# A change to a kernel

A Trainium2 kernel in raw Bass. Each change is traced through the code before it is run; then its result is given, and at the end why.

## The kernel

This version passes the check below. Parts that the changes do not touch are left out, as marked.

~~~python
import math
from contextlib import ExitStack
import concourse.bass as bass
from concourse import mybir
F32 = mybir.dt.float32
BF16 = mybir.dt.bfloat16
I32 = mybir.dt.int32
ALU = mybir.AluOpType
ACT = mybir.ActivationFunctionType
AX = mybir.AxisListType
ds = bass.ds
P = 128
B, S, D = 2, 2048, 256
T = B * S
NT = T // P
KD = D // P
H, HS = 16, 16
# ... lines 18 to 22 left out
CH = 512
TPC = CH // P
NC = T // CH
CPB = S // CH
QT = S // P
HG = 4
NG = B * H // HG
GPB = NG // B
GR = HG * HS
AG = D + E
QPART = (0, 0, 1, 0, 2, 1)
KPART = (0, 1, 0, 2, 0, 1)
ROWS = len(QPART) * HS
FULL = ROWS + 3
MASKED = -1e30
# ... lines 38 to 55 left out
DEEP = 3
class Chain:
    def __init__(self, eng, sem):
        self.eng, self.sem, self.base, self.turn, self.n = eng, sem, 0, 0, 0
    def enter(self, turn):
        self.base, self.n, self.turn = self.base + self.n, 0, turn
    def leave(self, turns, per):
        assert self.n == per, (self.n, per)
        self.base, self.turn, self.n = self.base + turns * per, 0, 0
    def mark(self, ins):
        ins.then_inc(self.sem, 1)
        self.n += 1
        return self.base + self.turn + self.n
    def link(self, ins):
        self.eng.wait_ge(self.sem, self.mark(ins))
# ... lines 71 to 74 left out
MRING = 4
def max_units():
    out = []
    for qc in range(CPB):
        units = [("max", h, t, k0, min(CH, P * (t + 1) - k0)) for h in range(HG)
                 for t in range(TPC * qc, TPC * (qc + 1)) for k0 in range(0, P * (t + 1), CH)]
# ... lines 81 to 84 left out
EU = [(h, qc, kt, max(0, kt * P - qc * CH))
      for qc in range(CPB) for kt in range(TPC * (qc + 1)) for h in range(HG)]
MU = max_units()
NM, NE = len(MU), len(EU)
STEPS = NE // HG
# ... lines 90 to 93 left out
LAST_STEP = [max(n // HG for n in range(NE) if EU[n][1] == qc) for qc in range(CPB)]
def period_plan(with_exp, with_max):
    out, m, late = [], 0, []
    for n in range(NE if with_exp else 0):
        out.append(("score", n))
        if n % HG == HG - 1 and n > HG:
            step = n // HG - 1
# ... lines 101 to 119 left out
KEYS_STEP = max(n // HG for n in range(NE) if EU[n][2] < QT // 2)
# ... lines 121 to 125 left out
def job_table():
# ... lines 127 to 137 left out
    number, bank, before, last = {}, {}, {}, {}
    for i, (job, b) in enumerate(out):
        number[job], bank[job], before[job] = i, b, last.get(b, -1) + 1
        last[b] = i
    return number, bank, before
JOB, BANK, BEFORE = job_table()
HRING, ARING, AHEAD, XRING, BEHIND = 4, 6, 3, 3, 2
LOGEXP = "natural_log_exp_and_others"
TURN = 6 * math.log(2.0)
def build(nc, x, aw, ab, pw, pb, ln_g, ln_b, abel_w, abel_b, gate_w, gate_b, experts, b2, gens, gens_t,
          mix_w, mix_b, in_wt, conv_w, conv_b, xp_wt, dt_wt, dt_b, a_log, dd, out_wt, tern_wt, alpha, tern_b, out):
    with ExitStack() as ctx:
        ctx.enter_context(nc.allow_non_contiguous_dma(reason="vectors of a few hundred elements"))
        def sb(name, shape, dt=F32, at=ctx):
            return at.enter_context(nc.sbuf_tensor(name, shape, dt))
        def sem(name):
            return ctx.enter_context(nc.semaphore(name))
        def dram(name, shape, dt=F32):
            return nc.dram_tensor(name, shape, dt, kind="Internal").ap()
        def row(t):
            return t.rearrange("(a n) -> a n", a=1)
        def cols(t):
            return t.rearrange("(k p) -> p k", p=P)
        def rows(t):
            return t.rearrange("(t p) d -> p t d", p=P)
        def fat(t):
            return t.rearrange("(k p) n -> p k n", p=P)
        qk_d = dram("qk_parts", [3, 2, NG * GR, S], BF16)
        v_d = dram("v_rows", [T, D])
        xr_d = dram("residual_rows", [T, D])
        ab_d = dram("abel_rows", [T, D])
        at_d = dram("attn_rows", [T, D])
        max_d = dram("max_rows", [CPB, 3, HG * CH], BF16)
        x1_d = dram("x1_rows", [T, D])
        x2_d = dram("x2_rows", [T, D])
        xs_d = dram("expert_in", [NBLK * BR, D])
        ys_d = dram("expert_out", [NBLK * BR, YW])
        x1T_d = dram("x1_columns", [P, KD, T])
        dt_d = dram("step_rows", [2, KI, 2, 4, 8, 2, CH])
        ps = ctx.enter_context(nc.psum_tensor("ps", [P, 8, 512], F32))
        idf = sb("idf", [P, P])
        inw = sb("inw", [P, KD, 2 * INNER])
        cw = sb("cw", [P, KI, TAPS])
        cb = sb("cb", [P, KI])
        xpw = sb("xpw", [P, KI, NX])
        dtw = sb("dtw", [2 * NS + RANK, INNER])
        dtb = sb("dtb", [P, KI])
        A = sb("A", [P, KI, NS])
        Dv = sb("Dv", [P, KI])
# ... lines 187 to 193 stand in the diff
        wt = sb("wt", [P, TOPK, NT], at=m0)
        eid = sb("eid", [P, NBLK], at=m0)
        eidi = sb("eidi", [P, NBLK], I32, at=m0)
        adot = sb("adot", [P, NT], at=m0)
        rwb = sb("rwb", [P, D], at=m0)
        rot = sb("rot", [P, KD, D], at=m0)
        tbb = sb("tbb", [P, 1, D], at=m0)
        alph = sb("alph", [P, 1], at=m0)
        tw = sb("tw", [P, KD, D], at=m0)
        mixb = sb("mixb", [P, 1], at=m0)
        mixw = sb("mixw", [P, 2, D], at=m0)
        wpj = sb("wpj", [P, KD, D], at=m0)
        m1 = ExitStack()
        ga = sb("ga", [P, NROT, KD, D], at=m1)
        gt = sb("gt", [P, NROT, KD, D], at=m1)
        gb = sb("gb", [P, NROT, KD, D], at=m1)
        er = sb("er", [P, NROT, KD, D], at=m1)
        et = sb("et", [P, NROT, KD, D], at=m1)
        kid = sb("kid", [P, TAYLOR, KD, D], BF16, at=m1)
        nrm = sb("nrm", [P, 8], at=m1)
        nri = sb("nri", [P, 8], I32, at=m1)
        X1 = sb("X1", [P, NT // 2, D], at=m1)
        XN1 = sb("XN1", [P, NT // 2, D], at=m1)
        XN0 = sb("XN0", [P, NT // 2, D], at=m1)
        X0 = sb("X0", [P, NT // 2, D], at=m1)
        st = sb("st", [P, NT, 6], at=m1)
        sm = sb("sm", [P, 12, NT], at=m1)
        wqkv = sb("wqkv", [P, KD, 3 * D], at=m1)
        bqk = sb("bqk", [P, 4], at=m1)
        bvb = sb("bvb", [P, 1, D], at=m1)
        bpj = sb("bpj", [P, 1, D], at=m1)
        wag = sb("wag", [P, KD, AG], at=m1)
        bag = sb("bag", [96, 2, AG], at=m1)
        bag3 = sb("bag3", [96, AG], BF16, at=m1)
        ones_b = sb("ones_b", [96, P], BF16, at=m1)
        x2h = sb("x2h", [P, TPC, D], at=m1)
        xTc = sb("xTc", [P, KD, CH], at=m1)
        x2c = sb("x2c", [P, KD, CH], at=m1)
        qf = sb("qf", [P, 2, CH], at=m1)
        qr = sb("qr", [P, CH], at=m1)
        q3 = sb("q3", [P, 4, 3, CH], BF16, at=m1)
        Vc = sb("Vc", [P, TPC, D], at=m1)
        ABc = sb("ABc", [P, TPC, D], at=m1)
        lgt = sb("lgt", [P, NT, E], at=m1)
        X, XN = (X0, X1), (XN0, XN1)
        abm = et[:, 0:2, :, :].rearrange("p g k n -> p (g k) n")
        rwp, rwd, rwc = gt[:, 0, :, :], gt[:, 1, :, 0:P], gt[:, 2, 0, 0:KD]
        top = sb("top", [P, 6, NT, E], at=m1)
        tri = sb("tri", [P, P], at=m1)
        onet = sb("onet", [P, NT], at=m1)
        run = sb("run", [P, E, NT], at=m1)
        blk = sb("blk", [P, NBLK], at=m1)
        blki = sb("blki", [P, NBLK], I32, at=m1)
        ex = sb("ex", [P, 6, E], at=m1)
        exi = sb("exi", [P, 2, E], I32, at=m1)
        sl = sb("sl", [P, TOPK, NT], at=m1)
        m1.close()
        mw = ExitStack()
        we = sb("we", [P, WRING, EW], at=mw)
        b2b = sb("b2b", [P, WRING, D], at=mw)
        xg = sb("xg", [P, 2, TB, D], at=mw)
        m2 = ExitStack()
        x2g = sb("x2g", [P, TPC, D], at=m2)
        sidx = sb("sidx", [P, TPC, TOPK], I32, at=m2)
# ... lines 258 to 264 stand in the diff
        zero = sb("zero", [P, 1, D], at=m2)
        sb("gap", [P, 1056], at=m2)
        qk0 = sb("qk0", [P, 2, HG, S], BF16, at=m2)
        qk1 = sb("qk1", [P, 2, HG, S], BF16, at=m2)
        vg = sb("vg", [P, 2, QT, HG, 32], at=m2)
        vl = sb("vl", [P, QT, GR], at=m2)
        Pt = sb("Pt", [P, PRING, CH], at=m2)
        qs, ks = [[t[:, w, :, :] for t in (qk0, qk1)] for w in range(2)]
        m2.close()
        m4 = ExitStack()
        sb("gap4", [P, 2048], at=m4)
        xgT = sb("xgT", [P, KD, BR], at=m4)
        hT = sb("hT", [P, KF, BR], at=m4)
        yb = sb("yb", [P, 2, TB, YW], at=m4)
        yp = sb("yp", [P, D], at=m4)
        m4.close()
        w1 = we[:, :, 0:KD * DF].rearrange("p w (k f) -> p w k f", k=KD)
        w2 = we[:, :, KD * DF:KD * DF + KF * D].rearrange("p w (k n) -> p w k n", k=KF)
        b1 = we[:, :, EW - KF:EW]
        mw.close()
        m3 = ExitStack()
        yg = sb("yg", [P, DEEP, TPC, TOPK, YW], at=m3)
        inx = sb("inx", [P, DEEP, 3, TPC, D], at=m3)
        atT = sb("atT", [P, KD, CH], at=m3)
        mot = sb("mot", [P, 2, TPC, D], at=m3)
        moT = sb("moT", [P, KD, CH], at=m3)
        gz = sb("gz", [P, 2, TOPK, TPC], at=m3)
        ge = sb("ge", [P, 2, TPC], at=m3)
        gw = sb("gw", [P, 2, TOPK, TPC], at=m3)
        gm = sb("gm", [P, 2, TPC], at=m3)
        x1c = sb("x1c", [P, TPC, D], at=m3)
        x1s = sb("x1s", [P, TPC, 6], at=m3)
        x1v = sb("x1v", [P, TPC, 2], at=m3)
        x1e = sb("x1e", [P, TPC], at=m3)
        x1l = sb("x1l", [P, TPC], at=m3)
        x1r = sb("x1r", [P, TPC], at=m3)
        x1q = sb("x1q", [P, TPC], at=m3)
        x1n = sb("x1n", [P, TPC, D], at=m3)
        x1T = sb("x1T", [P, KD, CH], at=m3)
        x1o = sb("x1o", [P, 2, TPC, D], at=m3)
        tq = sb("tq", [P, KD, D], at=m3)
        tsum = sb("tsum", [P, 8], at=m3)
        m3.close()
        m0.close()
# ... lines 309 to 351 left out
        s_full, s_free = sem("s_full"), sem("s_free")
# ... lines 353 to 372 left out
        dtr_base = [16 * 2 * len(QPART) * NG // 2] * 4 + [16 * NG] * 2
# ... lines 374 to 383 left out
        def _(sp):
# ... lines 385 to 408 left out
            def load_stack(g, par, w, part):
                half = slice(part * (S // 2), (part + 1) * (S // 2))
                for c in range(len(QPART)):
                    src = qk_d[(QPART, KPART)[w][c], w, ds(g * GR, GR), half].rearrange("(h d) t -> d h t", h=HG)
                    sp.dma_start((qs, ks)[w][par][c * HS:(c + 1) * HS, :, half], src).then_inc(s_qk[par][part], 16)
# ... lines 414 to 423 left out
            def store_projected(b, c, n):
# ... lines 425 to 434 left out
                sp.dma_start(rows(xr_d)[:, ds(n * TPC, TPC), :], X[b][:, ds(c * TPC, TPC), :]).then_inc(s_xrd, 16)
            with sp.Fori(0, CPB) as c:
# ... lines 437 to 455 left out
            def store_max(g, par, qc):
# ... lines 457 to 459 left out
                sp.dma_start(qs[par][ROWS:FULL, :, qc * CH:(qc + 1) * CH],
                             max_d[qc].rearrange("a (h n) -> a h n", h=HG)).then_inc(s_mrow[qc], 16)
# ... lines 462 to 466 left out
            def period(g, par, plan, base, more, stack):
# ... lines 468 to 472 left out
                for r, u in enumerate(steps):
# ... lines 474 to 476 left out
                    if not more and r == len(steps) - 1:
                        sp.wait_ge(s_sent, NG + 1)
# ... lines 479 to 482 left out
                    if u[0] == "back":
                        sp.wait_ge(s_free, base + (r + 1))
# ... lines 485 to 514 left out
            with sp.Fori(0, NG // 2 - 1) as i:
# ... lines 516 to 518 left out
            period(NG - 2, 0, FULL_PLAN, NM + (NG - 2) * NR, True, False)
            period(NG - 1, 1, LAST_PLAN, NM + (NG - 1) * NR, False, False)
# ... lines 521 to 534 left out
            sp.wait_ge(s_aod, 16 * (NG * CPB + 1))
# ... lines 536 to 616 left out
        def _(pool):
# ... lines 618 to 621 left out
            po.mark(pool.memset(idb[:, :], 0.0))
            po.mark(pool.memset(mask_q[:, :], 0.0))
# ... lines 624 to 626 left out
            for m in (idf, idb):
                pool.affine_select(out=m[:, :], in_=m[:, :], compare_op=ALU.not_equal, fill=1.0, base=0,
                                   pattern=[[-1, P]], channel_multiplier=1).then_inc(s_const, 1)
            pool.affine_select(out=mask_q[:, :], in_=mask_q[:, :], compare_op=ALU.is_ge, fill=MASKED, base=0,
# ... lines 631 to 642 left out
            for n in range(NC):
                own = slice(n % CPB * TPC, (n % CPB + 1) * TPC)
                xr = X[n // CPB][:, own, :]
                pool.wait_ge(s_x2h, n + 1)
                po.link(pool.tensor_tensor(xr, xr, XN[n // CPB][:, own, :], ALU.add))
# ... lines 648 to 654 left out
            for par in range(2):
                pool.memset(ks[par][ROWS:FULL, :, :], 1.0).then_inc(s_stack, 1)
# ... lines 657 to 659 left out
            def spread(g, par):
                pool.wait_ge(s_vl, (g + 1) * 16)
                alone(pool)
                pool.tensor_copy(vg[:, par, :, :, 0:HS], vl[:, :, :].rearrange("p t (h d) -> p t h d", h=HG)).then_inc(s_vg, 1)
            def scatter(c):
                pool.wait_ge(s_x2g, c * 16 + 16)
                alone(pool)
                po.link(pool.tensor_copy(sidx[:, :, :], slot[:, ds(c * TPC, TPC), :]))
# ... lines 668 to 686 left out
            with pool.Fori(0, NG // 2 - 1) as i:
                po.enter(i * 2)
# ... lines 689 to 695 left out
                po.leave(NG // 2 - 1, 2)
            triangles(NG - 2, range(CPB - 1))
            pool.wait_ge(s_pv, (NG - 2) * STEPS + 2)
            spread(NG - 1, 1)
            scatter(NG - 2)
            triangles(NG - 2, (CPB - 1,))
            triangles(NG - 1, range(CPB - 1))
            scatter(NG - 1)
            triangles(NG - 1, (CPB - 1,))
            stage_end(pool, 2)
            stage_end(pool, 3)
            def gather(c):
                for t in range(TPC):
                    for k in range(TOPK):
                        i = c * TPC + t
                        pool.indirect_dma_start(yg[:, c % DEEP, t, k, :], None, ys_d[:, :],
                                                bass.IndirectOffsetOnAxis(ap=slot[:, i, k:k + 1], axis=0)).then_inc(s_yg[c % DEEP], 16)
# ... lines 713 to 805 left out
        def _(act):
            ac = Chain(act, c_act)
            def deviation(h, k):
                own = slice(h * (NT // 2), (h + 1) * (NT // 2))
                act.wait_ge(s_var, 3 * h + k + 1)
                act.activation(sm[:, 6 * k + 3, own], sm[:, 6 * k + 2, own], ACT.Sqrt).then_inc(s_std, 1)
# ... lines 812 to 816 left out
            def abel_gate(n):
                act.wait_ge(s_abm, n + 1)
                for t in range(TPC):
                    i = n * TPC + t
                    ins = act.activation(abm[:, t, :], abm[:, t, :], ACT.Copy, accum_out=adot[:, i:i + 1])
                ins.then_inc(s_adot, 1)
            def first_norm(n):
                act.wait_ge(s_var, 3 * (n // CPB) + 2)
                for t in range(TPC):
                    i = n * TPC + t
                    j = i % (NT // 2)
                    ins = act.activation(XN[n // CPB][:, j, :], X[n // CPB][:, j, :], ACT.Identity, bias=sm[:, 5, i:i + 1], scale=sm[:, 4, i:i + 1])
                ins.then_inc(s_xn, 1)
            def second_norm(n):
# ... lines 831 to 834 left out
                for t in range(TPC):
                    i = n * TPC + t
                    ins = act.activation(x2h[:, t, :], XN[n // CPB][:, i % (NT // 2), :], ACT.Copy, scale=sm[:, 10, i:i + 1])
                ins.then_inc(s_x2h, 1)
            first_norm(0)
            second_norm(0)
            for n in range(NC):
# ... lines 842 to 862 left out
                if n == 2:
                    act.wait_ge(s_nrm, 3)
                    act.activation(gb[:, :, :, :], gt[:, :, :, :], ACT.Copy, scale=nrm[:, 1:2]).then_inc(s_scaled, 1)
                    act.activation(er[:, :, :, :], ga[:, :, :, :], ACT.Copy, scale=nrm[:, 1:2]).then_inc(s_scaled, 1)
            abel_gate(NC - 1)
            def horner(k):
                for g in range(NROT):
                    act.wait_ge(s_hor, (TAYLOR - k) * NROT + g + 1)
                    act.activation(er[:, g, :, :], ps[:, 4 + g, :].rearrange("p (k n) -> p k n", k=KD), ACT.Copy,
                                   scale=1.0 / k).then_inc(s_hev, 1)
# ... lines 873 to 881 left out
                act.wait_ge(s_mir, i * NROT + (g + 1))
                act.activation(et[:, g, :, :], ps[:, 4 + g, :].rearrange("p (k n) -> p k n", k=KD), ACT.Copy).then_inc(s_mie, 1)
            def squared(i, g):
                act.wait_ge(s_sqp, i * NROT + (g + 1))
                act.activation(er[:, g, :, :], ps[:, 4 + g, :].rearrange("p (k n) -> p k n", k=KD), ACT.Copy).then_inc(s_sqe, 1)
            def turned_and_squared(i):
                for g in range(NROT):
                    turned(i, g)
                for g in range(NROT):
                    squared(i, g)
            for i in range(TWICE):
                turned_and_squared(i)
            more = act.value_load(nri[0:1, 1:2], min_val=1, max_val=200)
            with act.Fori(0, more) as i:
                turned_and_squared(i + TWICE)
            turned(more + TWICE, 0)
            act.wait_ge(s_fin, 1)
            act.activation(gb[:, 0, :, :], ps[:, 6, :].rearrange("p (k n) -> p k n", k=KD), ACT.Copy).then_inc(s_fev, 1)
            act.wait_ge(s_fin, 2)
            act.activation(rot[:, :, :], ps[:, 7, :].rearrange("p (k n) -> p k n", k=KD), ACT.Copy).then_inc(s_fev, 1)
            act.wait_ge(s_rw, KD + 1)
            act.activation(rwb[:, :], ps[:, 5, 0:D], ACT.Copy).then_inc(s_rw, 1)
            act.sem_inc(s_exp, NE)
            act.sem_inc(s_oT, 1)
            def evict(g, qc, base, plan):
                act.wait_ge(s_pv, g * STEPS + (LAST_STEP[qc] + 1 + 2))
                before = [r for r, u in enumerate(ring_of(plan)) if u == ("back", qc - 1)]
                act.wait_ge(s_full, base + (before[0] + 1 if before else 0))
                act.activation(oT[:, :], ps[:, 7, :], ACT.Copy).then_inc(s_oT, 1)
            def exps(g, base, plan):
                for n, (h, qc, kt, q0) in enumerate(EU):
                    if n % HG == 0:
                        act.wait_ge(s_pv, g * STEPS + (n // HG + 1))
                    act.wait_ge(s_score, g * NE + (n + 1))
                    act.activation(Pt[:, n % PRING, q0:CH], ps[:, 4 + n % SRING, q0:CH], ACT.Exp, scale=SCALE).then_inc(s_exp, 1)
# ... lines 917 to 923 stand in the diff
            def columns(i, k):
                act.wait_ge(s_tp, 2 * i + k + 1)
                act.activation(xgT[:, k, :], ps[:, 5 + k, 0:BR], ACT.Identity,
                               bias=lng[:, 1, k:k + 1], scale=lng[:, 0, k:k + 1]).then_inc(s_xgT, 1)
            def gelu(i, f):
                act.wait_ge(s_hid, i * KF + f + 1)
                act.activation(hT[:, f, :], ps[:, (i * KF + f) % 3, 0:BR], ACT.Gelu, bias=b1[:, i % WRING, f:f + 1]).then_inc(s_gelu, 1)
            for k in range(KD):
                columns(0, k)
            for i in range(NBLK):
                for f in range(KF):
                    gelu(i, f)
                if i + 1 < NBLK:
                    for k in range(KD):
                        columns(i + 1, k)
            stage_end(act, 3)
            act.wait_ge(s_tw, 4 * 16)
            for k in range(KD):
                act.activation(tq[:, k, :], tw[:, k, :], ACT.Abs, accum_out=tsum[:, k:k + 1]).then_inc(s_abs, 1)
            act.preload_act_table_set(LOGEXP)
            def gate_exp(c):
                act.wait_ge(s_gz, c + 1)
                act.activation(ge[:, c % 2, :], gz[:, c % 2, 0, :], ACT.Exp, scale=-1.0).then_inc(s_ge, 1)
            def weighted(c):
                act.wait_ge(s_gw, c + 1)
                if c > 1:
                    act.wait_ge(s_mop, c - 1)
                for t in range(TPC):
                    ins = act.activation(mot[:, c % 2, t, :], yg[:, c % DEEP, t, 0, 0:D], ACT.Copy, scale=gw[:, c % 2, 0, t:t + 1])
                ins.then_inc(s_mo0, 1)
                act.wait_ge(s_ci[c % DEEP], c // DEEP * 48 + 48)
                for t in range(TPC):
                    ab = inx[:, c % DEEP, 1, t, :]
                    ins = act.activation(ab, ab, ACT.Copy, scale=gm[:, c % 2, t:t + 1])
                ins.then_inc(s_abg, 1)
# ... lines 959 to 971 left out
            def deviation_1(c):
                act.wait_ge(s_x1e, c + 1)
                ac.link(act.activation(x1l[:, :], x1e[:, :], ACT.Ln))
                act.activation(x1r[:, :], x1l[:, :], ACT.Exp, scale=-0.5).then_inc(s_x1r, 1)
# ... lines 976 to 997 left out
            ac.link(act.activation(fix[:, 5:6], fix[:, 7:8], ACT.Copy, scale=-1.0))
# ... lines 999 to 1027 left out
            def below_above(m, d):
                t, l = te[:, d, :], tl[:, d, :]
                ac.mark(act.activation(l, t, ACT.Relu, bias=fix[:, 0:1], scale=-1.0))
# ... lines 1031 to 1034 left out
                ac.mark(act.activation(t, t, ACT.Exp, bias=fix[:, 1:2], scale=-1.0))
                ac.settle()
            def logarithm(m, d):
# ... lines 1038 to 1041 left out
                ac.mark(act.activation(q, t, ACT.Square, bias=fix[:, 2:3], scale=1.0 / math.sqrt(3.0)))
# ... lines 1043 to 1064 left out
            def decay(k):
# ... lines 1066 to 1069 left out
                for a in range(2):
                    g = 4 * (2 * hf + a) + i
                    ins = act.activation(dA[:, k % ARING, a, :], dA[:, k % ARING, a, :], ACT.Exp, scale=A[:, d, g:g + 1])
                ins.then_inc(s_dA, 1)
# ... lines 1074 to 1140 left out
        def _(dve):
# ... lines 1142 to 1144 left out
            def moments(h):
                own, v = slice(h * (NT // 2), (h + 1) * (NT // 2)), half_rows(h)
                dve.wait_ge(s_x[h], 16)
                for i in range(NT // 2):
                    dv.mark(dve.bn_stats(st[:, h * (NT // 2) + i, :], X[h][:, i, :]))
                dv.settle()
                dv.link(dve.tensor_tensor(v[0], st[:, own, 1], st[:, own, 4], ALU.add))
                dv.link(dve.tensor_tensor(v[1], st[:, own, 1], st[:, own, 4], ALU.subtract))
                dv.link(dve.tensor_tensor(v[4], v[1], v[1], ALU.mult))
                dv.link(dve.tensor_tensor(v[5], st[:, own, 2], st[:, own, 5], ALU.add))
# ... lines 1155 to 1183 left out
            def norm_scale():
                dve.wait_ge(s_nrm, 2)
                dv.link(dve.tensor_reduce(nrm[:, 0:1], ps[:, 4:6, 0:512], AX.XY, ALU.max))
# ... lines 1187 to 1233 left out
            dve.tensor_reduce(sm[:, 1, :], tmp, AX.X, ALU.add).then_inc(s_top, 1)
# ... lines 1235 to 1238 left out
            both, place = top[:, 4, :, :], top[:, 5, :, :]
            dve.tensor_tensor(both, s0, s1, ALU.add).then_inc(s_cnt, 1)
            dve.wait_ge(s_cnt, 2)
            before = ps[:, 0, 0:NT * E].rearrange("p (t e) -> p t e", e=E)
            total = ps[:, 1, 0:NT * E].rearrange("p (t e) -> p t e", e=E)
            dve.wait_ge(s_pos, 1)
            for e in range(E):
                dv.mark(dve.tensor_tensor_scan(run[:, e, :], onet[:, :], total[:, :, e], 0.0, ALU.mult, ALU.add))
            dv.settle()
            dv.link(dve.tensor_scalar(exi[:, 0, :], run[:, :, NT - 1], float(BR - 1), None, ALU.add))
            dv.link(dve.tensor_single_scalar(exi[:, 1, :], exi[:, 0, :], BR.bit_length() - 1, ALU.logical_shift_right))
            dv.link(dve.tensor_copy(ex[:, 0, :], exi[:, 1, :]))
            dv.link(dve.tensor_tensor_scan(ex[:, 1, :], onet[:, 0:E], ex[:, 0, :], 0.0, ALU.mult, ALU.add))
            dv.link(dve.tensor_tensor(ex[:, 2, :], ex[:, 1, :], ex[:, 0, :], ALU.subtract))
            dv.link(dve.tensor_scalar(ex[:, 3, :], ex[:, 2, :], float(BR), None, ALU.mult))
            dv.link(dve.tensor_tensor(place, before, run[:, :, :].rearrange("p e t -> p t e"), ALU.add))
            dv.link(dve.tensor_tensor(place, place, total, ALU.subtract))
            dv.link(dve.tensor_tensor(place, place, ex[:, 3:4, :].broadcast_to([P, NT, E]), ALU.add))
            for k, sk in enumerate((s0, s1)):
                dv.link(dve.tensor_tensor(tmp, sk, place, ALU.mult))
                dv.link(dve.tensor_reduce(sl[:, k, :], tmp, AX.X, ALU.add))
                dv.link(dve.tensor_copy(slot[:, :, k], sl[:, k, :]))
                dv.link(dve.tensor_copy(wt[:, k, :], sm[:, 4 + k, :]))
            dv.mark(dve.tensor_copy(blk[:, :], blki[:, :]))
            dv.link(dve.memset(eid[:, :], 0.0))
            for e in range(E):
                dv.link(dve.scalar_tensor_tensor(out=eid[:, :], in0=blk[:, :], scalar=ex[:, 1, e:e + 1], in1=eid[:, :],
                                                 op0=ALU.is_ge, op1=ALU.add))
            dv.link(dve.tensor_scalar(eid[:, :], eid[:, :], float(E - 1), None, ALU.min))
            dv.link(dve.tensor_copy(eidi[:, :], eid[:, :]))
            stage_end(dve, 1)
            def ring(gm, gx, base, plan):
                for r, u in enumerate(ring_of(plan)):
                    slot = ps[:, r % MRING, :]
                    dve.wait_ge(s_full, base + (r + 1))
# ... lines 1274 to 1283 stand in the diff
                        qc = u[1]
                        if plan is not FIRST_PLAN:
                            dve.wait_ge(s_mrow[qc], gm * 16)
                        v = slot[0:HG * TPC, 0:P]
                        dv.link(dve.tensor_copy(n3[:, qc, 0, :], v))
                        dve.tensor_tensor(nr[:, :], v, n3[:, qc, 0, :], ALU.subtract).then_inc(s_free, 1)
                        dve.wait_ge(s_free, base + (r + 1))
                        dv.link(dve.tensor_copy(n3[:, qc, 1, :], nr[:, :]))
                        dve.tensor_tensor(n3[:, qc, 2, :], nr[:, :], n3[:, qc, 1, :], ALU.subtract).then_inc(s_mr, 1)
                        dve.wait_ge(s_mr, gm * CPB + (qc + 1))
                    else:
                        qc = u[1]
                        v = slot[:, 0:CH].rearrange("p (t h c) -> p t h c", t=TPC, h=HG)
                        dv.link(dve.reciprocal(rec[:, :, :], v[:, :, :, HS]))
                        dve.wait_ge(s_aod, gx * (16 * CPB) + (qc + 1) * 16)
                        o = ao[:, :, :].rearrange("p t (h d) -> p t h d", h=HG)
# ... lines 1300 to 1305 stand in the diff
            dv.link(dve.tensor_reduce(rwc, rwp, AX.X, ALU.add))
# ... lines 1307 to 1316 stand in the diff
                par, n = i % 2, TB * i + t
                y = yb[:, par, t, 0:D]
                dve.wait_ge(s_dn, n + 1)
                if i > 1:
                    dve.wait_ge(s_ys[par], 16 * (i // 2))
                dve.tensor_tensor(y, ps[:, 3 + t, 0:D], b2b[:, i % WRING, :], ALU.add).then_inc(s_yr, 1)
                dve.wait_ge(s_yr, n + 1)
                dv.link(dve.tensor_tensor(yp[:, :], y, rwb[:, :], ALU.mult))
                dve.tensor_reduce(yb[:, par, t, D:YW], yp[:, :], AX.X, ALU.add).then_inc(s_yb, 1)
            dv.straight()
            for i in range(NBLK):
                for t in range(TB):
                    result(i, t)
            stage_end(dve, 3)
            dv.straight()
            dve.wait_ge(s_abs, 2)
            dve.tensor_tensor(tsum[:, 2:3], tsum[:, 0:1], tsum[:, 1:2], ALU.add).then_inc(s_tern, 1)
            dve.wait_ge(s_tern, 2)
            dv.link(dve.tensor_scalar(tsum[:, 3:4], ps[:, 3, 0:1], 0.7 / (D * D), None, ALU.mult))
            dv.link(dve.tensor_scalar(tsum[:, 4:5], tsum[:, 3:4], -1.0, None, ALU.mult))
            dv.mark(dve.tensor_scalar(tq[:, :, :], tw[:, :, :], tsum[:, 3:4], None, ALU.is_gt))
            dv.link(dve.tensor_scalar(tw[:, :, :], tw[:, :, :], tsum[:, 4:5], None, ALU.is_lt))
            dv.link(dve.tensor_tensor(tw[:, :, :], tq[:, :, :], tw[:, :, :], ALU.subtract))
            dve.tensor_scalar(tw[:, :, :], tw[:, :, :], alph[:, 0:1], None, ALU.mult).then_inc(s_tern, 1)
            def gate_in(c):
                dve.wait_ge(s_yg[c % DEEP], (c // DEEP + 1) * (16 * TPC * TOPK))
                z = gz[:, c % 2, :, :]
                dv.link(dve.tensor_tensor(z, yg[:, c % DEEP, :, :, D].rearrange("p t k -> p k t"), wt[:, :, c * TPC:(c + 1) * TPC], ALU.mult))
                dv.link(dve.tensor_tensor(z[:, 0, :], z[:, 0, :], z[:, 1, :], ALU.add))
                dve.scalar_tensor_tensor(out=z[:, 0, :], in0=z[:, 0, :], scalar=mixb[:, 0:1], in1=adot[:, c * TPC:(c + 1) * TPC],
                                         op0=ALU.add, op1=ALU.add).then_inc(s_gz, 1)
            def gate_out(c):
                dve.wait_ge(s_ge, c + 1)
                g, e = gm[:, c % 2, :], ge[:, c % 2, :]
                if c > 1:
# ... lines 1352 to 1358 left out
            def moe(c):
                dve.wait_ge(s_mo0, c + 1)
                for t in range(TPC):
                    m = mot[:, c % 2, t, :]
                    ins = dve.scalar_tensor_tensor(out=m, in0=yg[:, c % DEEP, t, 1, 0:D], scalar=gw[:, c % 2, 1, t:t + 1],
                                                   in1=m, op0=ALU.mult, op1=ALU.add)
                ins.then_inc(s_mo, 1)
# ... lines 1366 to 1380 left out
            def normed(c):
# ... lines 1382 to 1388 left out
                for t in range(TPC):
                    ins = dve.tensor_scalar(x1n[:, t, :], x1c[:, t, :], x1v[:, t, 0:1], x1q[:, t:t + 1], ALU.subtract, ALU.mult)
                    dv.mark(ins)
# ... lines 1392 to 1426 left out
            dv.link(dve.tensor_scalar(A[:, :, :], A[:, :, :], -1.0, MASKED, ALU.mult, ALU.max))
# ... lines 1428 to 1437 left out
            def scan(k, a):
# ... lines 1439 to 1447 left out
                ins = dve.tensor_tensor_scan(hh[:, k % HRING, a, :], dA[:, k % ARING, a, :], ps[:, 2 * (k % XRING) + a, :],
                                             start, ALU.mult, ALU.add)
                if a:
                    ins.then_inc(s_h, 1)
# ... lines 1452 to 1467 left out
        def _(pe):
            def mm(o, lhsT, rhs, start=True, stop=True, **kw):
                return pe.matmul(o, lhsT, rhs, start=start, stop=stop, **kw)
            def half(bank, m):
                return ps[:, bank, m * D:(m + 1) * D]
            pe.wait_ge(s_const, 5 + TAYLOR)
            def norms():
                pe.wait_ge(s_nrm, 1)
                pe.wait_ge(s_qf, 2 * 4 + 2)
                for g in range(NROT + 1):
                    for k in range(KD):
                        last = mm(half(4 + g // 2, g % 2), ones_s[:, :], gb[:, min(g, NROT - 1), k, :], k == 0, k == KD - 1)
                last.then_inc(s_nrm, 1)
            def horner(k, g):
# ... lines 1482 to 1484 left out
                for m in range(KD):
                    mm(half(b, m), idb[:, :], kid[:, k - 1, m, :], True, False)
                    if k == TAYLOR:
                        last = mm(half(b, m), idf[:, :], er[:, g, m, :], False, True)
                    else:
                        for j in range(KD):
                            last = mm(half(b, m), gb[:, g, j, m * P:(m + 1) * P], er[:, g, j, :], False, j == KD - 1)
# ... lines 1492 to 1503 left out
            def square(i, g):
                pe.wait_ge(s_mie, i * NROT + (g + 1))
                for m in range(KD):
                    for j in range(KD):
                        last = mm(half(4 + g, m), et[:, g, j, m * P:(m + 1) * P], er[:, g, j, :], j == 0, j == KD - 1)
                last.then_inc(s_sqp, 1)
            def squares():
                more = pe.value_load(nri[0:1, 1:2], min_val=1, max_val=200)
                with pe.Fori(0, more) as i:
# ... lines 1513 to 1519 left out
            def rotation():
                for m in range(KD):
                    for j in range(KD):
                        last = mm(half(6, m), er[:, 1, j, m * P:(m + 1) * P], et[:, 0, j, :], j == 0, j == KD - 1)
                last.then_inc(s_fin, 1)
                pe.wait_ge(s_fev, 1)
                for m in range(KD):
                    for j in range(KD):
                        last = mm(half(7, m), gb[:, 0, j, m * P:(m + 1) * P], er[:, 2, j, :], j == 0, j == KD - 1)
                last.then_inc(s_fin, 1)
                pe.wait_ge(s_rw, KD)
                for k in range(KD):
                    last = mm(ps[:, 5, k * P:(k + 1) * P], ones_s[:, :], rwd[:, k, :])
# ... lines 1533 to 1538 left out
            for n in range(NC):
# ... lines 1540 to 1555 left out
                for m in range(4):
                    pe.wait_ge(s_qf, n * 4 + (m + 1))
                    for k in range(KD):
                        last = mm(ps[:, 4 + m % 2, :], wqkv[:, k, m * P:(m + 1) * P], xTc[:, k, :], k == 0, k == KD - 1)
# ... lines 1560 to 1562 left out
                for t in range(TPC):
                    o = ps[:, t, 0:AG]
                    for k in range(KD):
                        mm(o, x2c[:, k, t * P:(t + 1) * P], wag[:, k, :], k == 0, False)
                    last = mm(o, ones_b[0:65, :], bag3[0:65, :], False, True)
# ... lines 1568 to 1571 left out
                for t in range(TPC):
                    o = half(6 + t // 2, t % 2)
                    for k in range(KD):
                        last = mm(o, xTc[:, k, t * P:(t + 1) * P], wqkv[:, k, 2 * D:3 * D], k == 0, k == KD - 1)
# ... lines 1576 to 1587 left out
            mm(ps[:, 0, 0:NT * E], tri[:, :], both)
            mm(ps[:, 1, 0:NT * E], ones_s[:, :], both).then_inc(s_cnt, 1)
# ... lines 1590 to 1594 left out
            def attention(g, gm, base, plan, par, loads, between=()):
                r, done = 0, 0
                for step, u in enumerate(plan):
                    while done < len(between) and done * (len(plan) - 4) < (step - 1) * len(between):
                        work, args = between[done]
                        work(*args)
                        done += 1
                    if u[0] == "score":
                        n = u[1]
                        h, qc, kt, q0 = EU[n]
                        if n == 0 or EU[n - 1][1] != qc:
                            pe.wait_ge(s_mrow[qc], g * 16 + 16)
                        back = n - SRING if n >= SRING else max(k for k in range(NE) if k % SRING == n) - NE
                        pe.wait_ge(s_exp, g * NE + (back + 1 + NE))
                        o = ps[:, 4 + n % SRING, q0:CH]
                        mm(o, ks[par][0:FULL, h, kt * P:(kt + 1) * P],
                           qs[par][0:FULL, h, qc * CH + q0:(qc + 1) * CH]).then_inc(s_score, 1)
                        continue
                    if u[0] == "pv":
                        p = u[1]
                        _, qc, kt, q0 = EU[HG * p]
                        if kt >= TPC * qc:
                            pe.wait_ge(s_tri, g * ND + (DIAGONAL.index(HG * p) + HG))
                        else:
                            pe.wait_ge(s_exp, g * NE + (HG * (p + 1) + NE))
                        if p == 0:
                            pe.wait_ge(s_vg, g + 1)
                        if kt == 0:
                            pe.wait_ge(s_oT, g * CPB + (qc + 1))
                        for h in range(HG):
                            last = mm(ps[32 * h:32 * h + 32, 7, q0:CH], vg[:, par, kt, h, :], Pt[:, (HG * p + h) % PRING, q0:CH],
                                      kt == 0, kt == TPC * (qc + 1) - 1, tile_position=(0, 32 * h))
                        last.then_inc(s_pv, 1)
                        continue
                    bank = r % MRING
                    if base + r >= MRING:
                        pe.wait_ge(s_free, base + (r - MRING + 1))
                    if u[0] == "max":
# ... lines 1633 to 1643 stand in the diff
                    else:
                        pe.wait_ge(s_oT, g * CPB + (u[1] + 2))
                        for t in range(TPC):
                            last = pe.transpose(ps[:, bank, t * P:(t + 1) * P], oT[:, t * P:(t + 1) * P], idf[:, :])
                    last.then_inc(s_full, 1)
                    r += 1
            series = [(horner, (k, g)) for k in range(SPLIT - 1, 0, -1) for g in range(NROT)]
            series += [(first_mirror, (g,)) for g in range(NROT)] + [(square, (0, g)) for g in range(NROT)]
            for i in range(1, TWICE):
                series += [(mirror, (i, g)) for g in range(NROT)] + [(square, (i, g)) for g in range(NROT)]
            attention(None, 0, 0, FIRST_PLAN, 1, 192, series)
            squares()
            rotation()
            pe.wait_ge(s_stack, 2)
            for g in range(NG - 1):
                attention(g, g + 1, NM + g * NR, FULL_PLAN, g % 2, 192 * ((g + 1) // 2 + 1))
            attention(NG - 1, None, NM + (NG - 1) * NR, LAST_PLAN, 1, None)
            stage_end(pe, 2)
            def rows_in(i, k):
                pe.wait_ge(s_xg[i % 2], i // 2 * 16 + 16)
                if i:
                    pe.wait_ge(s_xgT, KD * i)
                for t in range(TB):
                    last = pe.transpose(ps[:, 5 + k, t * P:(t + 1) * P], xg[:, i % 2, t, k * P:(k + 1) * P], idf[:, :])
                last.then_inc(s_tp, 1)
            def hidden(i, f):
                n = i * KF + f
                if f == 0:
                    pe.wait_ge(s_we[i % WRING], i // WRING * 32 + 32)
                    pe.wait_ge(s_xgT, KD * (i + 1))
                if n > 2:
                    pe.wait_ge(s_gelu, n - 2)
                for k in range(KD):
                    last = mm(ps[:, n % 3, 0:BR], w1[:, i % WRING, k, f * P:(f + 1) * P], xgT[:, k, :], k == 0, k == KD - 1)
                last.then_inc(s_hid, 1)
            def down(i, t):
                if i:
                    pe.wait_ge(s_yr, TB * (i - 1) + t + 1)
                for f in range(KF):
                    if t == 0:
                        pe.wait_ge(s_gelu, i * KF + f + 1)
                    last = mm(ps[:, 3 + t, 0:D], hT[:, f, t * P:(t + 1) * P], w2[:, i % WRING, f, :], f == 0, f == KF - 1)
# ... lines 1686 to 1712 left out
            def project(c):
# ... lines 1714 to 1717 left out
                for t in range(TPC):
                    o = half(4 + t // 2, t % 2)
                    for k in range(KD):
                        mm(o, atT[:, k, t * P:(t + 1) * P], wpj[:, k, :], k == 0, False)
                    for k in range(KD):
                        last = mm(o, moT[:, k, t * P:(t + 1) * P], rot[:, k, :], False, k == KD - 1)
# ... lines 1724 to 1732 left out
            def ternary(c):
                pe.wait_ge(s_x1T, c + 1)
                for t in range(TPC):
                    o = half(6 + t // 2, t % 2)
                    for k in range(KD):
                        last = mm(o, x1T[:, k, t * P:(t + 1) * P], tw[:, k, :], k == 0, k == KD - 1)
                last.then_inc(s_tout, 1)
            pe.wait_ge(s_tern, 1)
            mm(ps[:, 3, 0:1], ones_s[:, :], tsum[:, 2:3]).then_inc(s_tern, 1)
# ... lines 1742 to 1760 left out
            def project_x(m, d):
# ... lines 1762 to 1764 left out
                for i in range(KD):
                    last = mm(o, inw[:, i, d * P:(d + 1) * P], xin[:, m % 2, i, :], i == 0, i == KD - 1)
                last.then_inc(s_jfull, 1)
            def conv(m, d, part):
                o = begin(f"c{d}", m)
                if part == 0:
                    pe.wait_ge(s_jfree, JOB[f"x{d}", m] + 1)
                for j in (2 * part, 2 * part + 1):
                    last = mm(o, Cd[:, d, j, :], xraw[:, d, j:j + CH], j == 0, j == TAPS - 1)
                if part == 1:
                    last.then_inc(s_jfull, 1)
            def project_xp(m, part):
                o = begin("xp", m)
                pe.wait_ge(s_xs, m + 1)
                for d in (2 * part, 2 * part + 1):
                    last = mm(o[0:NX, :], xpw[:, d, :], xs[:, m % 2, d, :], d == 0, d == KI - 1)
                if part == 1:
                    last.then_inc(s_jfull, 1)
            def project_dt(m, d):
                o = begin(f"dt{d}", m)
                pe.wait_ge(s_jfree, JOB["xp", m] + 1)
                mm(o, dtw[2 * NS:, d * P:(d + 1) * P], xps[2 * NS:, :], tile_position=(2 * NS, 0)).then_inc(s_jfull, 1)
            def spread_BC(m, w):
                o = begin("BC"[w], m)
                mm(o, pickBC[:, w, :], xps[0:2 * NS, :]).then_inc(s_jfull, 1)
            def project_z(m, d):
                o = begin(f"z{d}", m)
                for i in range(KD):
                    last = mm(o, inw[:, i, INNER + d * P:INNER + (d + 1) * P], xin[:, m % 2, i, :], i == 0, i == KD - 1)
                last.then_inc(s_jfull, 1)
            def output(n, a, t):
# ... lines 1796 to 1798 left out
                for d in range(KI):
                    last = mm(o, zs[:, n % 2, d, (2 * a + t) * P:(2 * a + t + 1) * P], outw[:, d, :], d == 0, d == KI - 1)
                if t == 1:
                    last.then_inc(s_jfull, 1)
            def spread_dtx(k):
# ... lines 1804 to 1806 left out
                for j in range(4):
                    r = 32 * j
                    last = mm(ps[:, 2 * ((k + j // 2) % XRING) + j % 2, :], pick8[r:r + 32, i, :], dtx[r:r + 32, par, d, :],
                              tile_position=(r, 0))
                last.then_inc(s_dxb, 2)
            def reduce(p):
                n, par, d, i, hf = unit_of(2 * p)
                if i == 0:
                    pe.wait_ge(s_yz, p // 4)
                    mm(ps[:, 6, :], Dd[:, d, :], xs[:, par, d, :], True, False)
                pe.wait_ge(s_Ch, 2 * p + 2)
                for j in range(4):
                    last = mm(ps[32 * j:32 * j + 32, 6, :], fold[:, i, :], Ch[:, (2 * p + j // 2) % 6, j % 2, :], False, i == 3,
# ... lines 1820 to 1904 left out
~~~

## The check

Each version is built for the chip and then run in the instruction-level simulator with its race detector on. The run must end, and the outputs must be finite and agree with the reference within bounds. A version can fail by a data race, a semaphore race, a deadlock, NaN or inf, wrong values, a read of memory that it has not written, or a refusal by the build. The simulator fills memory that was never written with NaN and refuses most reads of bytes that still belong to an earlier tile.

## Change 1, to the kernel above

~~~diff
--- before.py
+++ after.py
@@ -187,7 +187,7 @@
         outw = sb("outw", [P, KI, D])
         m0 = ExitStack()
         idb = sb("idb", [P, P], BF16, at=m0)
-        mask_q = sb("mask_q", [P, P], BF16, at=m0)
+        mask_q = sb("mask_q", [P, P], at=m0)
         ones_s = sb("ones_s", [P, P], at=m0)
         lng = sb("lng", [P, 2, KD], at=m0)
         slot = sb("slot", [P, NT, TOPK], I32, at=m0)
@@ -258,7 +258,7 @@
         oT = sb("oT", [P, CH], at=m2)
         ao = sb("ao", [P, TPC, GR], at=m2)
         rec = sb("rec", [P, TPC, HG], at=m2)
-        mp = sb("mp", [P, CPB, HG, TPC, CPB], at=m2)
+        mp = sb("mp", [P, CPB, HG, TPC, 1 + CPB], at=m2)
         mn = sb("mn", [P, CPB, HG * TPC], at=m2)
         n3 = sb("n3", [HG * TPC, CPB, 3, P], BF16, at=m2)
         nr = sb("nr", [HG * TPC, P], at=m2)
@@ -917,7 +917,7 @@
                     if n % HG == HG - 1 and n // HG - 1 in LAST_STEP:
                         evict(g, EU[n - HG][1], base, plan)
                 evict(g, CPB - 1, base, plan)
-            with act.Fori(0, NG - 1) as g:
+            for g in range(NG - 1):
                 exps(g, g * NR + NM, FULL_PLAN)
             exps(NG - 1, NM + (NG - 1) * NR, LAST_PLAN)
             stage_end(act, 2)
@@ -1274,10 +1274,18 @@
                     if u[0] == "max":
                         _, h, t, k0, n = u
                         qc = t // TPC
-                        dve.tensor_reduce(mp[:, qc, h, t % TPC, k0 // CH:k0 // CH + 1], slot[:, 0:n], AX.X, ALU.max).then_inc(s_free, 1)
+                        part, plain = mp[:, qc, h, t % TPC, 1 + k0 // CH:2 + k0 // CH], n
+                        if k0 + n == P * (t + 1):
+                            plain = n - P
+                            own = slot[:, plain:n]
+                            ins = dve.tensor_tensor_reduce(out=own, in0=own, in1=mask_q[:, :], scale=1.0, scalar=MASKED,
+                                                           op0=ALU.add, op1=ALU.max, accum_out=mp[:, qc, h, t % TPC, 0:1])
+                        if plain:
+                            ins = dve.tensor_reduce(part, slot[:, 0:plain], AX.X, ALU.max)
+                        ins.then_inc(s_free, 1)
                         if (h, t) == (HG - 1, TPC * (qc + 1) - 1) and k0 + n == P * (t + 1):
                             dve.wait_ge(s_free, base + (r + 1))
-                            dve.tensor_reduce(mn[:, qc, :], mp[:, qc, :, :, 0:qc + 1].rearrange("p h t w -> p (h t) w"), AX.X,
+                            dve.tensor_reduce(mn[:, qc, :], mp[:, qc, :, :, 0:qc + 2].rearrange("p h t w -> p (h t) w"), AX.X,
                                               ALU.max, negate=True).then_inc(s_mn, 1)
                             dve.wait_ge(s_mn, gm * CPB + (qc + 1))
                     elif u[0] == "turn":
@@ -1300,6 +1308,7 @@
                         r4 = rec[:, :, :].rearrange("p t (h a) -> p t h a", a=1).broadcast_to([P, TPC, HG, HS])
                         dve.tensor_tensor(o, v[:, :, :, 0:HS], r4, ALU.mult).then_inc(s_free, 1)
                         dve.wait_ge(s_free, base + (r + 1))
+            dv.link(dve.memset(mp[:, :, :, :, :], MASKED))
             ring(0, None, 0, FIRST_PLAN)
             dve.wait_ge(s_fev, 2)
             dv.link(dve.tensor_tensor(rwp, rot[:, :, :], mixw[:, 1:2, :].broadcast_to([P, KD, D]), ALU.mult))
@@ -1307,10 +1316,8 @@
             for k in range(KD):
                 dve.tensor_scalar(rwd[:, k, :], idf[:, :], rwc[:, k:k + 1], None, ALU.mult).then_inc(s_rw, 1)
             dv.straight()
-            with dve.Fori(0, NG - 1) as g:
-                dv.enter(g * 12)
+            for g in range(NG - 1):
                 ring(g + 1, g, g * NR + NM, FULL_PLAN)
-                dv.leave(NG - 1, 12)
             ring(None, NG - 1, NM + (NG - 1) * NR, LAST_PLAN)
             stage_end(dve, 2)
             def result(i, t):
@@ -1633,11 +1640,8 @@
                         _, h, t, k0, n = u
                         if (h, t, k0) in ((0, 0, 0), (0, QT // 2, 0)):
                             pe.wait_ge(s_qk[1 - par][t // (QT // 2)], loads)
-                        diagonal = k0 + n == P * (t + 1)
                         last = mm(ps[:, bank, 0:n], qs[1 - par][0:ROWS, h, t * P:(t + 1) * P],
-                                  ks[1 - par][0:ROWS, h, k0:k0 + n], True, not diagonal)
-                        if diagonal:
-                            last = mm(ps[:, bank, n - P:n], idb[:, :], mask_q[:, :], False, True)
+                                  ks[1 - par][0:ROWS, h, k0:k0 + n])
                     elif u[0] == "turn":
                         pe.wait_ge(s_mn, gm * CPB + (u[1] + 1))
                         last = pe.transpose(ps[0:HG * TPC, bank, 0:P], mn[:, u[1], :], idf[:, :])
~~~

### Trace

**Step 1. The hunks in order.**
- `mask_q` becomes fp32: 512 B per partition, was 256, in `m0`.
- `mp` gains a column, `[P, 4, 4, 4, 5]`: 1280 B, was 1024, in `m2`.
- Act: the `Fori` over `exps` becomes a Python loop of seven turns (NG = 2·16/4 = 8).
- DVE `ring`, "max": diagonal units run `tensor_tensor_reduce` (PSUM slot, `mask_q`, `mp` column 0), the rest goes to column `1 + k0 // CH`; the `mn` reduce takes `0:qc + 2`.
- DVE: a memset of `mp` to MASKED before the first ring.
- DVE: the group loop is unrolled; `dv.enter` and `dv.leave` go.
- PE: the mask matmul goes; the score matmul starts and stops alone.

**Step 2. `mask_q` as fp32.** Pool writes it with `pool.memset(mask_q[:, :], 0.0)` and `affine_select`, both free of dtype assumptions as printed. The only matmul that read it, against bf16 `idb`, is removed, so no mixed-dtype matmul is left. Does DVE read it before Pool fills it? DVE's read follows `dve.wait_ge(s_full, base + (r + 1))`; that increment comes from PE, which earlier passed `pe.wait_ge(s_const, 5 + TAYLOR)`. PE's own former read relied on that same wait for the mask. The order carries through.

**Step 3. Mask arithmetic.** The removed matmul computed idbᵀ·mask_q, which adds mask_q[p, j] to columns `n - P:n`. The new op adds mask_q[p, j] to `slot[:, n-P:n]`, the same element. `op1=max`, seeded with MASKED, gives the row maximum over the diagonal block.

**Step 4. Columns by hand.**
- h=0, t=0, k0=0: n=128, diagonal, `plain`=0. Only the fused op runs; `ins` is bound. Column 1 stays at the memset value.
- t=3: n=512, diagonal, `plain`=384: column 0 and column 1.
- t=4, qc=1: k0=0 gives n=512, 512≠640, so column 1 from 512 columns; k0=512 gives n=128, column 0 only. Column 2 stays MASKED.
- t=15, qc=3: k0=0, 512, 1024 give columns 1, 2, 3; k0=1536 gives column 0 and column 4.

The reduce over `0:qc + 2` covers columns 0..qc+1, at most 5 of 5. Columns never written by a unit (t a multiple of 4) hold MASKED from the memset for all groups, since no later unit touches them. The h and t steps are 20 and 5 elements, so `p (h t) w` merges.

**Step 5. Operand legality.** `in0` is PSUM and `in1` SBUF, so there is one PSUM tensor input, within the limit the Trainium skill states for VectorE. The in-place output is fp32, a 4-byte dtype that VectorE may write to PSUM. All operands start at partition 0. The fused op has one SBUF tensor input.

**Step 6. Order inside the slot.** On a diagonal unit with `plain`>0 the fused op carries no increment; the following `tensor_reduce` does. Could PE overwrite the bank, or the `mn` reduce run, before the fused op ends? The skill calls VectorE's queue strict FIFO, and says a next op that is held does not start until the pipe empties, though this is no fence for data. The two ops touch disjoint slot columns and disjoint `mp` columns. PE waits `s_free` of the second; `mp` is read after `dve.wait_ge(s_free, base + (r + 1))`. `moe` groups four instructions under one increment likewise. The next ring's writes of `mp[:, qc]` come after the wait on `s_mn`. This closes on completion of the later instruction in a FIFO queue.

**Step 7. PSUM contents.** The score matmul now has `start` and `stop` both true over `0:n`, and the DVE reads exactly 0:n. A later matmul into the bank starts its own group, so the DVE's in-place write cannot be accumulated onto.

**Step 8. Unrolled loops.** With g=0: `s_mrow` ≥ 16, `s_aod` ≥ 0+16·(qc+1), base NM. With g=6: base NM+6·NR, gm=7. These are the register values the loop computed. Chain: FULL_PLAN links 2 per turn and 1 per back, four each, 12 per period. That agrees with the removed `dv.leave(NG - 1, 12)`; unrolled, `self.n` counts 84. The body of `straight` is left out, but it already stood before and after this loop. Act's NE=4·(4+8+12+16)=160 exps per group keep the same thresholds. The added `dv.link` of the memset advances the same counter before its wait.

**Step 9. Does the growth of `mp` move `qk0` onto live bytes?** `m2` overlays `m1`, and `gap` places `qk0`. `qk0` moves 256 B later relative to `m1`. From `mw`'s end to `qk0` was 13152+4224=17376 B. Several sizes (`WRING`, `EW`, `TAYLOR`) are left out. With the plausible DF=1024, WRING=3, TB=2, NROT=3, TAYLOR=10, `qk0` started exactly at `XN0`: 56416+17376=73792=41024+32768. Its 32768 B then covered `XN0` and `X0`. The shift would put its last 256 B on the head of `st`, tiles 0 to 10, used only in `moments(0)` on the printed lines. Loads of group 0 need batch-0 projections, which follow `first_norm`'s wait on `s_var`, hence those reads. `qk1`, `vg` and `vl` move by 256 B inside m1 tensors they already covered, on the same estimate.

**Step 10. The early memset of `mp`.** It sits after `stage_end(dve, 1)`, but ahead of the `s_full` wait that used to precede the first `mp` write. On the estimate, the bytes lie in `XN1`. Readers on the printed lines: Act's `second_norm` for chunk 5, and Pool's `tensor_tensor(xr, xr, XN...)`. Act's read precedes the gate logits that DVE's routing consumes. Pool's is covered by `stage_end`, whose body is left out. A stage boundary called by every engine would plausibly close it, but the printed lines do not prove that. The access pattern has four free dims, all contiguous.

**Step 11. Space.** `m0` and `m2` grow by 512 B together. Act's Pt wait allows two steps in flight, suggesting PRING=8 and an end near 204 KB in decimal, several KB under 208 KiB. The constants are not printed, so this stays an estimate.

**Step 12. Weighing.** The arithmetic, columns, PSUM rules and semaphore counts all close. The riskiest new access is the memset of `mp` over former `m1` bytes; `stage_end(dve, 1)` just before it is the line expected to close it. The next is the 256 B move of `qk0`, expected to land on dead statistics. Should either fail, it would be a data race. The forecast is a pass.

Verdict before the run: it passes the check (chance of passing: 73 in 100).

### Result

The version passed the check. It also gave the right result on a Trainium2 chip.

## Why change 1 passed

A near version read memory that it had not written, or went out of bounds:

~~~text
RuntimeError: Attempt to read data for sbuf tensor nr2 (id: 86) accessed memory that's potentially conflicting with
  - XN1 (line 152, 
~~~

From that version to this one (the hunks that bear on the fault; one other is left out):

~~~diff
--- before.py
+++ after.py
@@ -188,5 +188,5 @@
         m0 = ExitStack()
         idb = sb("idb", [P, P], BF16, at=m0)
-        mask_q = sb("mask_q", [P, P], BF16, at=m0)
+        mask_q = sb("mask_q", [P, P], at=m0)
         ones_s = sb("ones_s", [P, P], at=m0)
         lng = sb("lng", [P, 2, KD], at=m0)
@@ -259,11 +259,10 @@
         ao = sb("ao", [P, TPC, GR], at=m2)
         rec = sb("rec", [P, TPC, HG], at=m2)
-        mp = sb("mp", [P, CPB, HG, TPC, CPB], at=m2)
+        mp = sb("mp", [P, CPB, HG, TPC, 1 + CPB], at=m2)
         mn = sb("mn", [P, CPB, HG * TPC], at=m2)
         n3 = sb("n3", [HG * TPC, CPB, 3, P], BF16, at=m2)
         nr = sb("nr", [HG * TPC, P], at=m2)
         zero = sb("zero", [P, 1, D], at=m2)
-        nr2 = sb("nr2", [P, P], at=m2)
-        sb("gap", [P, 1056-P], at=m2)
+        sb("gap", [P, 1056], at=m2)
         qk0 = sb("qk0", [P, 2, HG, S], BF16, at=m2)
         qk1 = sb("qk1", [P, 2, HG, S], BF16, at=m2)
@@ -1276,8 +1275,16 @@
                         _, h, t, k0, n = u
                         qc = t // TPC
-                        dve.tensor_tensor_reduce(out=slot[:, 0:128], in0=slot[:, 0:128], in1=nr2[:, 0:128], scale=1.0, scalar=MASKED, op0=ALU.add, op1=ALU.max, accum_out=mp[:, qc, h, t % TPC, k0 // CH:k0 // CH + 1]).then_inc(s_free, 1)
+                        part, plain = mp[:, qc, h, t % TPC, 1 + k0 // CH:2 + k0 // CH], n
+                        if k0 + n == P * (t + 1):
+                            plain = n - P
+                            own = slot[:, plain:n]
+                            ins = dve.tensor_tensor_reduce(out=own, in0=own, in1=mask_q[:, :], scale=1.0, scalar=MASKED,
+                                                           op0=ALU.add, op1=ALU.max, accum_out=mp[:, qc, h, t % TPC, 0:1])
+                        if plain:
+                            ins = dve.tensor_reduce(part, slot[:, 0:plain], AX.X, ALU.max)
+                        ins.then_inc(s_free, 1)
                         if (h, t) == (HG - 1, TPC * (qc + 1) - 1) and k0 + n == P * (t + 1):
                             dve.wait_ge(s_free, base + (r + 1))
-                            dve.tensor_reduce(mn[:, qc, :], mp[:, qc, :, :, 0:qc + 1].rearrange("p h t w -> p (h t) w"), AX.X,
+                            dve.tensor_reduce(mn[:, qc, :], mp[:, qc, :, :, 0:qc + 2].rearrange("p h t w -> p (h t) w"), AX.X,
                                               ALU.max, negate=True).then_inc(s_mn, 1)
                             dve.wait_ge(s_mn, gm * CPB + (qc + 1))
@@ -1302,4 +1309,5 @@
                         dve.tensor_tensor(o, v[:, :, :, 0:HS], r4, ALU.mult).then_inc(s_free, 1)
                         dve.wait_ge(s_free, base + (r + 1))
+            dv.link(dve.memset(mp[:, :, :, :, :], MASKED))
             ring(0, None, 0, FIRST_PLAN)
             dve.wait_ge(s_fev, 2)
~~~

The weakest place is the new second operand of `tensor_tensor_reduce` and the `mp` columns that no unit fills. Both need a writer before the first read.

`mask_q` has one. Pool runs `pool.memset(mask_q[:, :], 0.0)` and then `affine_select` on it. PE passes `pe.wait_ge(s_const, 5 + TAYLOR)` before any score, and DVE reads only after `dve.wait_ge(s_full, base + (r + 1))`. The buffer lies in `m0`, which stays open across the stages. For `mp`, rows with `t` a multiple of 4 never write their last column, yet `0:qc + 2` reads it. `dv.link(dve.memset(mp[:, :, :, :, :], MASKED))` fills it.

The near version read `in1=nr2[:, 0:128]`. The printed hunks, one being left out, show for `nr2` only a declaration in `m2` and this read, no writer. The message names `nr2` and `XN1`: the bytes still belonged to the `m1` tensor beneath. The rule, most reads of bytes still owned by an earlier tensor are refused, comes from the check and the message. This version drops `nr2` and reads `mask_q`.

Here the fused op's in-place output is fp32 in PSUM, with only one PSUM tensor input, as the Trainium skill requires of VectorE. Omitting the `mp` memset alone was not run.

The trace in hindsight. The forecast was right. Step 2, which finds the writer of `mask_q` and the wait before its read, and step 4, which finds the `mp` columns only the memset fills, decided it. The recount agrees: 13152+4224=17376 bytes, 160 exps per group, 12 links per group, 84 over seven.

Steps 9 and 11 rested on guessed constants (`WRING`, `NROT`, `TAYLOR`, `PRING`), and step 10 on the left-out body of `stage_end`. On step 9's layout `nr2` would start at byte 69568, inside `XN1` (57408 to 73792), which fits the near message. The pass settles, for the simulator, the doubts over the early `mp` memset, the 256 B shift of `qk0` and the space.

To carry over. When a masking step moves from a matmul to a VectorE op with a new SBUF operand, find that operand's writer and the wait before the first read, above all if it shares bytes with an earlier stage; check also that every reduced column is filled.
